# A change to a kernel

A Trainium2 kernel in raw Bass. Each change is traced through the code before it is run; then its result is given, and at the end why.

## The inputs

From the reference program:

~~~python
kernel_name = 'mk_macaron_d1_jaxref_r8_d968ab'
_drawn_inputs = setup_inputs
def setup_inputs(seed: int=0):
    np.random.seed(seed)
    _w = jnp.asarray
    def _L0_attn_setup():
        import jax, jax.numpy as jnp
        import numpy as np
        D_MODEL = 128
        N_HEADS = 4
        N_KV_HEADS = 2
        HEAD_DIM = D_MODEL // N_HEADS
        N_REP = N_HEADS // N_KV_HEADS
        EPS_RMS = 1e-06
        EPS_NORM = 1e-12
        def _rmsnorm(x, w):
            var = jnp.mean(jnp.square(x), axis=-1, keepdims=True)
            return x * jax.lax.rsqrt(var + EPS_RMS) * w
        def _l2norm(x):
            n = jnp.sqrt(jnp.sum(jnp.square(x), axis=-1, keepdims=True))
            return x / jnp.maximum(n, EPS_NORM)
        key = jax.random.key(seed)
        ks = jax.random.split(key, 8)
        B, L = (2, 512)
        s = 0.02
        return {'x': jax.random.normal(ks[0], (B, L, D_MODEL), dtype=jnp.float32), 'norm_w': jnp.ones((D_MODEL,), dtype=jnp.float32), 'Wq': jax.random.normal(ks[1], (D_MODEL, N_HEADS * HEAD_DIM), dtype=jnp.float32) * s, 'Wk': jax.random.normal(ks[2], (D_MODEL, N_KV_HEADS * HEAD_DIM), dtype=jnp.float32) * s, 'Wv': jax.random.normal(ks[3], (D_MODEL, N_KV_HEADS * HEAD_DIM), dtype=jnp.float32) * s, 'Wo': jax.random.normal(ks[4], (N_HEADS * HEAD_DIM, D_MODEL), dtype=jnp.float32) * s, 'gate': jnp.asarray(0.1, dtype=jnp.float32), 'log_temperature': jnp.asarray(np.log(10.0), dtype=jnp.float32)}
    _L0_attn_in = _L0_attn_setup()
    def _L0_ffn_setup():
        import jax, jax.numpy as jnp
        import numpy as np
        DIM = 128
        HIDDEN = 384
        SCALE = 1.0 / 127.0
        def _dequant(w_int, dtype):
            return w_int.astype(dtype) * jnp.asarray(SCALE, dtype)
        key = jax.random.key(seed)
        k_x, k_g, k_u, k_d = jax.random.split(key, 4)
        x = jax.random.normal(k_x, (4, 256, DIM), dtype=jnp.float32)
        w_gate = jax.random.randint(k_g, (HIDDEN, DIM), -127, 128, dtype=jnp.int32)
        w_up = jax.random.randint(k_u, (HIDDEN, DIM), -127, 128, dtype=jnp.int32)
        w_down = jax.random.randint(k_d, (DIM, HIDDEN), -127, 128, dtype=jnp.int32)
        return {'x': x, 'w_gate': w_gate, 'w_up': w_up, 'w_down': w_down}
    _L0_ffn_in = _L0_ffn_setup()
    _d = {'L0_attn_x': _L0_attn_in['x'], 'L0_attn_norm_w': _L0_attn_in['norm_w'], 'L0_attn_Wq': _L0_attn_in['Wq'], 'L0_attn_Wk': _L0_attn_in['Wk'], 'L0_attn_Wv': _L0_attn_in['Wv'], 'L0_attn_Wo': _L0_attn_in['Wo'], 'L0_attn_gate': _L0_attn_in['gate'], 'L0_attn_log_temperature': _L0_attn_in['log_temperature'], 'L0_ffn_w_gate': _L0_ffn_in['w_gate'], 'L0_ffn_w_up': _L0_ffn_in['w_up'], 'L0_ffn_w_down': _L0_ffn_in['w_down']}
    _x0 = _d['L0_attn_x']
    _d['L0_attn_x'] = jax.random.normal(jax.random.fold_in(jax.random.key(seed), 1), (8, 1024, 128), dtype=_x0.dtype)
    del _x0
    return _d
def setup_inputs(seed=0):
    import zlib
    import numpy as np
    out = dict(_drawn_inputs(seed))
    spreads = {'L0_attn_norm_w': (1.0, 0.6)}
    factors = {'L0_attn_Wq': 64.0, 'L0_attn_Wk': 64.0, 'L0_attn_Wv': 64.0, 'L0_attn_Wo': 64.0}
    for name, (base, spread) in spreads.items():
        noise = np.random.default_rng([zlib.crc32(name.encode()), seed]).standard_normal(out[name].shape)
        drawn = base * np.exp(spread * noise) if base else spread * noise
        out[name] = jnp.asarray(drawn.astype(out[name].dtype))
    for name, factor in factors.items():
        out[name] = (out[name] * factor).astype(out[name].dtype)
    return out
~~~

## The kernel

This version passes the check below. Parts that the changes do not touch are left out, as marked.

~~~python
import concourse.bass as bass
from concourse import mybir
from contextlib import ExitStack
dt = mybir.dt
ALU = mybir.AluOpType
ACT = mybir.ActivationFunctionType
AXX = mybir.AxisListType.X
def macaron_kernel(nc, x, norm_w, wq, wk, wv, wo, gate, log_temp, w_gate, w_up, w_down, out):
    f32, f16, bf16, i32 = dt.float32, dt.float16, dt.bfloat16, dt.int32
    P = 128
    B, L, D = x.shape
    HID = w_gate.shape[0]
    NJ = HID // P
    DQ, DK = wq.shape[1], wk.shape[1]
    HD = 32
    NH, NKV = DQ // HD, DK // HD
    NQK = NH + NKV
    TPC = 4
    CH = TPC * P
    NT = B * L // P
    NC = NT // TPC
    TPB = L // P
    QCS = L // CH
    LN_EPS, RMS_EPS, L2_MIN = 1e-5, 1e-6, 1e-12
    QSCALE = 64.0
# ... lines 26 to 29 left out
    with ctx:
        def sb(name, shape, d=f32):
            return ctx.enter_context(nc.sbuf_tensor(name, shape, d))
        def sem(name):
            return ctx.enter_context(nc.semaphore(name))
        X = sb("X", [P, NT, D])
        ident16 = sb("ident16", [P, P], f16)
        ident32 = sb("ident32", [P, P])
        causal = sb("causal", [P, P], bf16)
        ones32 = sb("ones32", [P, HD])
# ... lines 40 to 49 left out
        NQKV = DQ + 2 * DK
# ... lines 51 to 53 left out
        pw = sb("pw", [P, 4])
        ipw = sb("ipw", [P, 4])
        lomax = sb("lomax", [P, 1])
        lo1 = sb("lo1", [1, 1])
        loflag = sb("loflag", [1, 1], i32)
# ... lines 59 to 66 stand in the diff
        lt_t = sb("lt_t", [P, 1])
        bns = sb("bns", [P, TPC, 6])
        MV = [sb(f"MV{i}", [P, TPC, 2]) for i in range(2)]
        RS = [sb(f"RS{i}", [P, TPC]) for i in range(2)]
        XN = sb("XN", [P, TPC, P])
        XS = [sb(f"XS{i}", [P, 2, TPC, P], f16) for i in range(2)]
        XT = [sb(f"XT{i}", [P, 2, CH], f16) for i in range(2)]
        SG = [sb(f"SG{i}", [P, CH]) for i in range(2)]
        H = [sb(f"H{i}", [P, CH]) for i in range(2)]
        HH = [sb(f"HH{i}", [P, NJ, CH], f16) for i in range(2)]
        HL = [sb(f"HL{i}", [P, NJ, CH], f16) for i in range(2)]
        rv = sb("rv", [P, TPC])
        RMS = sb("RMS", [P, TPC])
# ... lines 80 to 94 stand in the diff
        bank = [ctx.enter_context(nc.psum_tensor(f"bank{i}", [P, 2, CH], f32)) for i in range(4)]
        GU = bank[0:2]
# ... lines 97 to 104 stand in the diff
            "w", "wo_in", "one", "wready", "wprep", "wt", "wpe", "kact", "const")]
        (s_stat, s_rstd, s_xn, s_xh, s_xl, s_xp, s_xt, s_gu, s_silu, s_h, s_hh, s_hl, s_dn,
# ... lines 107 to 116 stand in the diff
                step(i, i)
            with eng.Fori(0, (n - head - tail) // 2) as it:
                for u in range(2):
                    step(head + u, it * 2 + (head + u))
            for i in range(n - tail, n):
                step(i, i)
        def tiles(c):
            return X[:, bass.ds(c * TPC, TPC), :] if not isinstance(c, int) else \
                X[:, c * TPC:(c + 1) * TPC, :]
# ... lines 126 to 129 left out
        def ffn_dve(e, ph):
            def stats(k, c):
                if ph == 0:
                    e.wait_ge(s_xin[k % 2], (c - k % 2) * 8 + 16)
                g = c + NC * ph
                if k >= 1 or ph:
                    e.wait_ge(s_stat, 2 * g)
                for t in range(TPC):
                    i = e.bn_stats(bns[:, t, :], tile(c, t))
                i.then_inc(s_stat, 1)
            def aggregate(k, c):
                for t in range(TPC):
                    i = e.bn_aggr(MV[k % 2][:, t, :], bns[:, t, :])
                i.then_inc(s_stat, 1)
            def normalise(k, c):
                g = c + NC * ph
                e.wait_ge(s_rstd, 2 * g + 2)
                if k >= 1 or ph:
                    e.wait_ge(s_xh, g)
                    e.wait_ge(s_xl, g)
                for t in range(TPC):
                    i = e.tensor_scalar(XN[:, t, :], tile(c, t), MV[k % 2][:, t, 0:1],
                                        RS[k % 2][:, t:t + 1], ALU.subtract, ALU.mult)
                i.then_inc(s_xn, 1)
            def xt_out(k, c):
                e.wait_ge(s_xp, c + NC * ph + 1)
                e.tensor_copy(XT[k % 2][:, :, :], XP).then_inc(s_xt, 1)
            def hidden(k, c, j):
                n = (c + NC * ph) * NJ + j
                q = (k * NJ + j) % 2
                e.wait_ge(s_silu, n + 1)
                if (k * NJ + j) >= 2 or ph:
                    e.wait_ge(s_hh, n - 1)
                    e.wait_ge(s_hl, n - 1)
                e.scalar_tensor_tensor(H[q][:, :], SG[q][:, :], k_isilu[:, 0:1], GU[q][:, 1, :],
                                       ALU.mult, ALU.mult).then_inc(s_h, 1)
            def residual(k, c):
                e.wait_ge(s_dn, c + NC * ph + 1)
# ... lines 168 to 195 stand in the diff
                g = c + NC * ph
                e.wait_ge(s_stat, 2 * g + 2)
                if k >= 2 or ph:
                    e.wait_ge(s_xn, g - 1)
                e.tensor_tensor(RS[k % 2][:, :], MV[k % 2][:, :, 1], eps_ln[:, :], ALU.add)\
                    .then_inc(s_rstd, 1)
                e.wait_ge(s_rstd, 2 * g + 1)
                e.tensor_tensor(RS[k % 2][:, :], RS[k % 2][:, :], nhalf[:, 0:TPC], ALU.pow)\
                    .then_inc(s_rstd, 1)
            def x_lo(k, c):
                e.wait_ge(s_xh, c + NC * ph + 1)
                e.tensor_tensor(XS[k % 2][:, 1, :, :], XN[:, :, :], XS[k % 2][:, 0, :, :],
                                ALU.subtract).then_inc(s_xl, 1)
            def h_lo(k, c, j):
                n = (c + NC * ph) * NJ + j
                e.wait_ge(s_hh, n + 1)
# ... lines 212 to 228 stand in the diff
                e.wait_ge(s_xn, g + 1)
                if k >= 2 or ph:
                    e.wait_ge(s_xp, g - 1)
                e.activation(XS[k % 2][:, 0, :, :], XN[:, :, :], ACT.Copy).then_inc(s_xh, 1)
# ... lines 233 to 240 left out
            def h_hi(k, c, j):
                n = (c + NC * ph) * NJ + j
                e.wait_ge(s_h, n + 1)
                if j == 0 and (k >= 2 or ph):
                    e.wait_ge(s_dn, c + NC * ph - 1)
# ... lines 246 to 262 stand in the diff
                e.wait_ge(s_xl, g + 1)
                if k >= 1 or ph:
# ... lines 265 to 270 left out
            def gate_up(k, c, j):
                n = (c + NC * ph) * NJ + j
                q = (k * NJ + j) % 2
                if j == 0:
                    e.wait_ge(s_xt, c + NC * ph + 1)
# ... lines 276 to 283 left out
            def down(k, c):
# ... lines 285 to 288 left out
                for t in range(TPC):
                    passes = [(hp, wp, j) for hp, wp in [(0, 0), (1, 0)] + [(0, 1)] * low
                              for j in range(NJ)]
                    for a, (hp, wp, j) in enumerate(passes):
                        i = e.matmul(DN[k % 2][:, t, :],
                                     (HH, HL)[hp][k % 2][:, j, t * P:(t + 1) * P],
                                     WT[:, wp, 2 * NJ + j, :], start=a == 0,
# ... lines 296 to 327 stand in the diff
        def att_pe(e):
            def scores(k, b, g, hp):
                qc, i = groups[g]
                n = width(g)
                q0 = (qc + 1) * CH - n
                G = b * NG + g
                if k * NG + g >= 1:
                    e.wait_ge(a_exp, 2 * G + hp - 1)
                diag = i >= TPC * qc
                for h in range(2):
                    o = SP_[hp][:, h, 0:n]
                    i_ = e.matmul(o, KT[k % 2][:, hp, i * P:(i + 1) * P],
                                  QT[k % 2][:, 2 * hp + h, q0:q0 + n], start=True, stop=True)
                if diag:
                    for h in range(2):
                        i_ = e.matmul(SP_[hp][:, h, 0:P], ident16[:, :], causal[:, :], start=False,
                                      stop=True, skip_group_check=True)
                i_.then_inc(a_s, 1)
            def weigh(k, b, g):
                qc, i = groups[g]
                n = width(g)
# ... lines 349 to 404 stand in the diff
                for g in range(NG):
                    if g + 1 < NG:
                        scores(k, b, g + 1, 0)
                        scores(k, b, g + 1, 1)
                    elif k + 1 < B:
# ... lines 410 to 423 stand in the diff
                G = b * NG + g
                for hp in range(2):
                    e.wait_ge(a_s, 2 * G + hp + 1)
                    if hp == 0 and k * NG + g >= 2:
# ... lines 428 to 479 stand in the diff
                e.wait_ge(a_stat, 2 * m + 2)
                if not first:
                    e.wait_ge(a_xn, m)
                    e.wait_ge(a_y, m)
                e.tensor_tensor(rv[:, :], MV[0][:, :, 1], eps_ln[:, :], ALU.add).then_inc(a_coef, 1)
                e.wait_ge(a_coef, 5 * m + 1)
                e.tensor_tensor(RMS[:, :], rv[:, :], eps_rms[:, :], ALU.mult).then_inc(a_coef, 1)
                e.wait_ge(a_coef, 5 * m + 2)
                e.tensor_tensor(RMS[:, :], RMS[:, :], MV[0][:, :, 1], ALU.add)
                e.tensor_tensor(rv[:, :], rv[:, :], nhalf[:, 0:TPC], ALU.pow).then_inc(a_coef, 1)
                e.wait_ge(a_coef, 5 * m + 3)
# ... lines 491 to 537 stand in the diff
            def stats(m, c, first=False):
                if not first:
                    e.wait_ge(a_coef, 5 * m)
                    e.wait_ge(a_stat, 2 * m)
# ... lines 542 to 548 stand in the diff
            def normalise(m, c, first=False):
                e.wait_ge(a_rstd, m + 1)
                if not first:
                    e.wait_ge(a_xl, m)
                for t in range(TPC):
# ... lines 554 to 662 stand in the diff
        def _(e):
            e.dma_start(X[:, 0:TPC, :], xt[:, 0:TPC, :]).then_inc(s_xin[0], 16)
# ... lines 665 to 674 left out
            for c in range(NC):
                e.wait_ge(s_res, NC + c + 1)
                e.dma_start(ot[:, c * TPC:(c + 1) * TPC, :], X[:, c * TPC:(c + 1) * TPC, :])\
                    .then_inc(s_out, 16)
            e.wait_ge(s_out, NC * 16)
        @block.gpsimd
        def _(e):
# ... lines 682 to 689 left out
            e.memset(ST[:, :, :, 3, :], 0.0).then_inc(s_const, 1)
# ... lines 691 to 701 left out
        def _(e):
            e.dma_start(qkvo[:, 0:DQ], wq).then_inc(s_wo_in, 16)
# ... lines 704 to 716 left out
        def _(e):
            n = [0]
            def link(i):
                n[0] += 1
                i.then_inc(s_one, 1)
                e.wait_ge(s_one, n[0])
# ... lines 723 to 738 left out
            e.tensor_scalar(m4[:, 3:4], m4[:, 2:3], 2.0, None, ALU.mult).then_inc(s_wprep, 1)
# ... lines 740 to 755 left out
            for r in range(3):
                e.wait_ge(s_wpe, 4 + r)
                lo, hi = 8 * r, min(8 * r + 8, 6 * NJ)
                src = bank[2 + r // 2][:, r % 2, :].bitcast(f16).rearrange("p (j n) -> p j n", n=P)
# ... lines 760 to 763 left out
            link(e.tensor_tensor(QKVO[:, 1, :], qkvo[:, :], QKVO[:, 0, :], ALU.subtract))
            link(e.tensor_scalar(k_silu[:, :], pw[:, 0:1], 1.0 / 127.0, None, ALU.mult))
            link(e.reciprocal(k_isilu[:, :], k_silu[:, :]))
# ... lines 767 to 774 stand in the diff
                .then_inc(s_wready, 1)
            e.wait_ge(s_const, 2)
# ... lines 777 to 780 left out
        def _(e):
# ... lines 782 to 799 left out
            def ffn(ph):
                with e.If(low > 0):
                    ffn_pe(e, ph, 1)
                with e.Else():
                    ffn_pe(e, ph, 0)
# ... lines 805 to 811 stand in the diff
def kernel(**inputs):
    import numpy as _np
# ... lines 814 to 829 left out
~~~

## The check

Each version is built for the chip and then run in the instruction-level simulator with its race detector on. The run must end, and the outputs must be finite and agree with the reference within bounds. A version can fail by a data race, a semaphore race, a deadlock, NaN or inf, wrong values, a read of memory that it has not written, or a refusal by the build. The simulator fills memory that was never written with NaN and refuses most reads of bytes that still belong to an earlier tile. The race detector takes semaphore waits and drains, with what follows from them, as order. Queue order serves between TensorE's matmuls and transposes, except in the row-tile case below; on another engine it does not order a compute instruction's write after an earlier compute instruction's read, whatever the distance. It also counts as data races, when nothing orders them, two engines on one PSUM bank and 32-partition quadrant, reads included; two matmuls from different row tiles of one tiling mode into one bank and quadrant; and two Pool instructions in which different Q7 cores both read or both write the same 16 partitions, the cores being counted from each operand's start partition. A wait on an engine's compute instruction covers its earlier compute instructions. Most reads of SBUF or PSUM bytes last written under another tensor's name are refused, padding included.

## Change 1, to the kernel above

~~~diff
--- before.py
+++ after.py
@@ -59,8 +59,7 @@
         k_silu = sb("k_silu", [P, 1])
         k_isilu = sb("k_isilu", [P, 1])
         k_ffn = sb("k_ffn", [P, 1])
-        k_p2 = sb("k_p2", [P, 1])
-        k_p64 = sb("k_p64", [P, 1])
+        k_lim = sb("k_lim", [P, 1])
         k_exp = sb("k_exp", [P, 1])
         k_wo = sb("k_wo", [P, 1])
         gate_t = sb("gate_t", [P, 1])
@@ -80,15 +79,17 @@
         A1 = sb("A1", [P, TPC])
         B1 = sb("B1", [P, TPC])
         SQ = sb("SQ", [P, TPC, NQK * HD])
-        SS = sb("SS", [P, TPC, NQK])
-        R = sb("R", [P, TPC, NQK])
+        SS = [sb(f"SS{i}", [P, TPC, NQK]) for i in range(2)]
+        R = [sb(f"R{i}", [P, TPC, NQK]) for i in range(2)]
         QN = sb("QN", [P, TPC, NQK, HD])
         ST = sb("ST", [P, TPC, NQK, 4, HD], f16)
         QT = [sb(f"QT{i}", [P, NH, L], f16) for i in range(2)]
         KT = [sb(f"KT{i}", [P, NKV, L], f16) for i in range(2)]
-        V = [sb(f"V{i}", [P, TPB, DK]) for i in range(2)]
+        V = [sb(f"V{i}", [P, TPB, NQKV]) for i in range(2)]
         PT = [sb(f"PT{i}", [P, NH, CH]) for i in range(2)]
+        PVS = sb("PVS", [P, 2, CH])
         RD = sb("RD", [P, CH])
+        bridge = sb("bridge", [P, 1])
         ON = sb("ON", [P, CH])
         OH = sb("OH", [P, CH], f16)
         OL = sb("OL", [P, CH], f16)
@@ -97,8 +98,7 @@
         XP = bank[2][:, 0, :].bitcast(f16).rearrange("p (s n) -> p s n", s=2)
         DN = [bank[3][:, i, :].rearrange("p (t d) -> p t d", t=TPC) for i in range(2)]
         SP_ = bank[0:2]
-        PV = bank[2][:, 0, :]
-        DEN = bank[2][:, 1, :]
+        PVD = bank[2][:, :, :]
         MB = [bank[3][:, i, :] for i in range(2)]
         s_xin = [sem(f"s_xin{i}") for i in range(2)]
         (s_w, s_wo_in, s_one, s_wready, s_wprep, s_wt, s_wpe, s_kact, s_const) = [sem("s_" + n) for n in (
@@ -107,10 +107,10 @@
          s_res, s_out) = [sem("s_" + n) for n in (
             "stat", "rstd", "xn", "xh", "xl", "xp", "xt", "gu", "silu", "h", "hh", "hl", "dn",
             "res", "out")]
-        (a_stat, a_rstd, a_coef, a_xn, a_y, a_xh, a_xl, a_sq, a_ss, a_r, a_hi, a_lo, a_full,
-         a_free, a_s, a_exp, a_pv, a_on, a_oh, a_ol) = [sem("a_" + n) for n in (
-            "stat", "rstd", "coef", "xn", "y", "xh", "xl", "sq", "ss", "r", "hi", "lo",
-            "full", "free", "s", "exp", "pv", "on", "oh", "ol")]
+        (a_stat, a_rstd, a_coef, a_xn, a_y, a_xh, a_xl, a_sq, a_ss, a_r, a_qn, a_hi, a_h2, a_lo, a_full,
+         a_free, a_cp, a_s, a_exp, a_pv, a_pvc, a_rd, a_on, a_oh, a_ol) = [sem("a_" + n) for n in (
+            "stat", "rstd", "coef", "xn", "y", "xh", "xl", "sq", "ss", "r", "qn", "hi", "h2", "lo",
+            "full", "free", "cp", "s", "exp", "pv", "pvc", "rd", "on", "oh", "ol")]
         block = ctx.enter_context(nc.Block())
         def drive(eng, step, n, head, tail):
             for i in range(head):
@@ -168,28 +168,31 @@
                 e.scalar_tensor_tensor(tiles(c), DN[k % 2], k_ffn[:, 0:1], tiles(c),
                                        ALU.mult, ALU.add).then_inc(s_res, 1)
             def step(k, c):
+                if k >= 2:
+                    residual(k - 2, c - 2)
+                if k + 2 < NC:
+                    normalise(k + 2, c + 2)
+                hidden(k, c, 0)
+                hidden(k, c, 1)
+                if k + 3 < NC:
+                    stats(k + 3, c + 3)
                 if k + 1 < NC:
                     xt_out(k + 1, c + 1)
-                hidden(k, c, 0)
-                if k + 2 < NC:
-                    stats(k + 2, c + 2)
-                    e.wait_ge(s_stat, 2 * (c + 2 + NC * ph) + 1)
-                hidden(k, c, 1)
-                if k + 2 < NC:
-                    aggregate(k + 2, c + 2)
+                if k + 3 < NC:
+                    e.wait_ge(s_stat, 2 * (c + 3 + NC * ph) + 1)
                 hidden(k, c, 2)
-                if k + 2 < NC:
-                    normalise(k + 2, c + 2)
-                if k >= 1:
-                    residual(k - 1, c - 1)
-            for c in range(2):
+                if k + 3 < NC:
+                    aggregate(k + 3, c + 3)
+            for c in range(3):
                 stats(c, c)
                 e.wait_ge(s_stat, 2 * (c + NC * ph) + 1)
                 aggregate(c, c)
-                normalise(c, c)
+                if c < 2:
+                    normalise(c, c)
                 if c == 0:
                     xt_out(0, 0)
-            drive(e, step, NC, 2, 2)
+            drive(e, step, NC, 3, 3)
+            residual(NC - 2, NC - 2)
             residual(NC - 1, NC - 1)
         def ffn_pool(e, ph):
             def rstd(k, c):
@@ -212,17 +215,20 @@
                 e.tensor_tensor(HL[k % 2][:, j, :], H[(k * NJ + j) % 2][:, :], HH[k % 2][:, j, :],
                                 ALU.subtract).then_inc(s_hl, 1)
             def step(k, c):
+                if k >= 1:
+                    h_lo(k - 1, c - 1, 2)
                 if k + 2 < NC:
-                    rstd(k + 2, c + 2)
+                    x_lo(k + 2, c + 2)
                 h_lo(k, c, 0)
                 h_lo(k, c, 1)
-                if k + 2 < NC:
-                    x_lo(k + 2, c + 2)
-                h_lo(k, c, 2)
-            for c in range(2):
+                if k + 3 < NC:
+                    rstd(k + 3, c + 3)
+            for c in range(3):
                 rstd(c, c)
-                x_lo(c, c)
-            drive(e, step, NC, 2, 2)
+                if c < 2:
+                    x_lo(c, c)
+            drive(e, step, NC, 3, 3)
+            h_lo(NC - 1, NC - 1, 2)
         def ffn_act(e, ph):
             def x_hi(k, c):
                 g = c + NC * ph
@@ -246,17 +252,19 @@
                 e.activation(HH[k % 2][:, j, :], H[(k * NJ + j) % 2][:, :], ACT.Copy)\
                     .then_inc(s_hh, 1)
             def step(k, c):
+                if k >= 1:
+                    h_hi(k - 1, c - 1, 2)
                 silu(k, c, 0)
+                if k + 2 < NC:
+                    x_hi(k + 2, c + 2)
                 silu(k, c, 1)
                 h_hi(k, c, 0)
                 silu(k, c, 2)
                 h_hi(k, c, 1)
-                if k + 2 < NC:
-                    x_hi(k + 2, c + 2)
-                h_hi(k, c, 2)
             for c in range(2):
                 x_hi(c, c)
-            drive(e, step, NC, 2, 2)
+            drive(e, step, NC, 3, 3)
+            h_hi(NC - 1, NC - 1, 2)
         def ffn_pe(e, ph, low):
             def x_t(k, c):
                 g = c + NC * ph
@@ -296,32 +304,45 @@
                                      stop=a == len(passes) - 1)
                 i.then_inc(s_dn, 1)
             def step(k, c):
-                if k + 1 < NC:
-                    x_t(k + 1, c + 1)
                 for j in range(NJ):
                     gate_up(k, c, j)
+                    if j == 1 and k + 1 < NC:
+                        x_t(k + 1, c + 1)
                 if k >= 1:
                     down(k - 1, c - 1)
             x_t(0, 0)
-            drive(e, step, NC, 2, 2)
+            drive(e, step, NC, 3, 3)
             down(NC - 1, NC - 1)
         groups = [(qc, i) for qc in range(QCS) for i in range(TPC * (qc + 1))]
         NG = len(groups)
-        USES = {1: [("wo", 1)], 2: [("x", 0)], 3: [("qkv", 0, 0), ("qkv", 0, 1)],
-                5: [("t", 0, 0), ("t", 0, 1)], 6: [("t", 0, 2), ("wo", 0)], 7: [("x", 1)],
-                8: [("qkv", 1, 0), ("qkv", 1, 1)], 10: [("t", 1, 0), ("t", 1, 1)],
-                11: [("t", 1, 2)]}
-        order = [u for g in sorted(USES) for u in USES[g]]
-        NU = len(order)
-        assert NU % 2 == 0
-        FIRST = [u for u in order if u[0] != "wo"]
-        BASE = len(FIRST) - 1
-        LAST = [("wo", 1), ("wo", 0)]
-        def misc(b, u, k=0):
-            if b is None:
-                return FIRST.index(u) % 2, FIRST.index(u)
-            q = (LAST if k == B - 1 else order).index(u)
-            return (BASE + q) % 2, b * NU + BASE + q
+        G0 = TPC
+        USES = {2: [("x", 0)], 3: [("qkv", 0, 0), ("qkv", 0, 1), ("x", 1)],
+                4: [("qkv", 1, 0), ("qkv", 1, 1)], 5: [("wo", 1)],
+                7: [("t", 0, 0), ("t", 0, 1)], 8: [("t", 0, 2), ("wo", 0)],
+                10: [("t", 1, 0), ("t", 1, 1)], 11: [("t", 1, 2)]}
+        FIRST = [("x", 0), ("qkv", 0, 0), ("qkv", 0, 1), ("x", 1), ("qkv", 1, 0), ("qkv", 1, 1)] + \
+                [("t", h, j) for h in range(2) for j in range(3)]
+        def uses_in(k, g):
+            return [u for u in USES.get(g, [])
+                    if not (u[0] != "wo" and k == B - 1) and not (u == ("wo", 1) and k == 0)]
+        seq = [(None, u) for u in FIRST] + [(k, u) for k in range(B) for g in range(NG)
+                                            for u in uses_in(k, g)] + [(B, ("wo", 1))]
+        reads = {a_cp: 0, a_free: 0}
+        USE = {}
+        for n, (k, u) in enumerate(seq):
+            s = a_cp if u[0] == "qkv" else a_free
+            reads[s] += 1
+            USE[k, u] = (n, s, reads[s])
+        PER = {a_cp: 4, a_free: 10, a_full: 14}
+        def at_batch(s, k, b, v):
+            return v if k is None or isinstance(b, int) else v + (b - k) * PER[s]
+        def await_full(e, k, b, u):
+            n = USE[k, u][0]
+            e.wait_ge(a_full, at_batch(a_full, k, b, n + 1))
+            return MB[n % 2]
+        def await_read(e, k, b, u):
+            n, s, v = USE[k, u]
+            e.wait_ge(s, at_batch(s, k, b, v))
         def width(g):
             qc, i = groups[g]
             return CH - max(0, i - TPC * qc) * P
@@ -349,56 +370,63 @@
                 G = b * NG + g
                 e.wait_ge(a_exp, 2 * G + 2)
                 if i == 0 and k * QCS + qc >= 1:
-                    e.wait_ge(a_on, b * QCS + qc)
+                    e.wait_ge(a_pvc, b * QCS + qc)
                 done = i >= TPC * qc
                 for h in range(NH):
-                    e.matmul(PV[HD * h:HD * h + HD, CH - n:CH], V[k % 2][:, i, HD * (h // 2):
-                             HD * (h // 2) + HD], PT[g % 2][:, h, 0:n], start=i == 0, stop=done,
-                             skip_group_check=True)
+                    v0 = DQ + DK + HD * (h // 2)
+                    e.matmul(PVD[HD * h:HD * h + HD, 0, CH - n:CH], V[k % 2][:, i, v0:v0 + HD],
+                             PT[g % 2][:, h, 0:n], start=i == 0, stop=done, skip_group_check=True)
                 for h in range(NH):
-                    i_ = e.matmul(DEN[HD * h:HD * h + HD, CH - n:CH], ones32[:, :],
+                    i_ = e.matmul(PVD[HD * h:HD * h + HD, 1, CH - n:CH], ones32[:, :],
                                   PT[g % 2][:, h, 0:n], start=i == 0, stop=done,
                                   skip_group_check=True)
                 i_.then_inc(a_pv, 1)
-            def use(b, q, n, u):
-                if not (isinstance(n, int) and n < 2):
-                    e.wait_ge(a_free, n - 1)
-                if u[0] == "qkv" and u[2] == 0:
-                    e.wait_ge(a_free, n)
+            def use(k, b, u):
+                rb = 0 if k is None else b + 1 if u[0] != "wo" else b - u[1]
+                n = USE[k, u][0]
+                q = n % 2
+                if n >= 2:
+                    pk, pu = seq[n - 2]
+                    if k is None or isinstance(b, int):
+                        await_read(e, pk, pk, pu)
+                    else:
+                        await_read(e, pk, b + (pk - k), pu)
                 m16 = MB[q].bitcast(f16)
                 if u[0] == "x":
-                    m = b * 2 + u[1]
-                    e.wait_ge(a_xl, m + 1)
+                    half = u[1]
+                    e.wait_ge(a_xl, rb * 2 + half + 1)
                     for part in range(2):
                         for t in range(TPC):
                             i_ = e.transpose(m16[:, (part * TPC + t) * P:(part * TPC + t + 1) * P],
-                                             XS[0][:, part, t, :], ident16[:, :])
+                                             XS[half][:, part, t, :], ident16[:, :])
                 elif u[0] == "qkv":
+                    half = u[1]
+                    await_read(e, k, b, ("x", half))
                     for t in range(2):
                         tt = 2 * u[2] + t
-                        o = MB[q][:, t * NQKV:(t + 1) * NQKV]
                         for a, (xp, wp) in enumerate([(0, 0), (1, 0), (0, 1)]):
-                            i_ = e.matmul(o, XT[0][:, xp, tt * P:(tt + 1) * P],
+                            i_ = e.matmul(MB[q][:, t * NQKV:(t + 1) * NQKV],
+                                          XT[half][:, xp, tt * P:(tt + 1) * P],
                                           QKVO[:, wp, 0:NQKV], start=a == 0, stop=a == 2)
                 elif u[0] == "t":
-                    m = b * 2 + u[1]
-                    e.wait_ge(a_lo, m + 1)
+                    e.wait_ge(a_lo, rb * 2 + u[1] + 1)
+                    e.wait_ge(a_h2, rb * 2 + u[1] + 1)
                     for h in range(2):
                         for t in range(TPC):
-                            i_ = e.transpose(m16[:, (h * TPC + t) * P:(h * TPC + t + 1) * P],
-                                             ST[:, t, 2 * u[2] + h, :, :].rearrange("p s d -> p (s d)"),
-                                             ident16[:, :])
+                            i_ = e.transpose(
+                                m16[:, (h * TPC + t) * P:(h * TPC + t + 1) * P],
+                                ST[:, t, 2 * u[2] + h, :, :].rearrange("p s d -> p (s d)"),
+                                ident16[:, :])
                 else:
-                    m = b * 2 + u[1]
-                    e.wait_ge(a_ol, m + 1)
+                    e.wait_ge(a_ol, rb * 2 + u[1] + 1)
                     for t in range(TPC):
                         for a, (o_, wp) in enumerate([(OH, 0), (OL, 0), (OH, 1)]):
                             i_ = e.matmul(MB[q][:, t * P:(t + 1) * P], o_[:, t * P:(t + 1) * P],
                                           QKVO[:, wp, NQKV:], start=a == 0, stop=a == 2)
                 i_.then_inc(a_full, 1)
             for u in FIRST:
-                use(0, *misc(None, u), u)
-            e.wait_ge(a_free, len(FIRST))
+                use(None, None, u)
+            await_read(e, None, None, FIRST[-1])
             scores(0, 0, 0, 0)
             scores(0, 0, 0, 1)
             def step(k, b):
@@ -410,14 +438,10 @@
                         scores(k + 1, b + 1, 0, 0)
                         scores(k + 1, b + 1, 0, 1)
                     weigh(k, b, g)
-                    for u in USES.get(g, []):
-                        if (u[0] != "wo" and k + 1 == B) or (u == ("wo", 1) and k == 0):
-                            continue
-                        rows_of = b + 1 if u[0] != "wo" else b - u[1]
-                        use(rows_of, *misc(b, u, k), u)
+                    for u in uses_in(k, g):
+                        use(k, b, u)
             drive(e, step, B, 1, 1)
-            n = B * NU + BASE - NU + len(LAST)
-            use(B - 1, n % 2, n, ("wo", 1))
+            use(B, B, ("wo", 1))
         def att_act(e):
             def exps(k, b, g):
                 n = width(g)
@@ -428,52 +452,63 @@
                         e.wait_ge(a_pv, G - 1)
                     e.activation(PT[g % 2][:, 2 * hp:2 * hp + 2, 0:n], SP_[hp][:, :, 0:n], ACT.Exp,
                                  scale=k_exp[:, 0:1]).then_inc(a_exp, 1)
-            def x_hi(m):
+            def x_hi(m, half):
                 e.wait_ge(a_xn, m + 1)
-                e.activation(XS[0][:, 0, :, :], XN[:, :, :], ACT.Copy).then_inc(a_xh, 1)
-            def squares(kk, m, b, half):
+                e.activation(XS[half][:, 0, :, :], XN[:, :, :], ACT.Copy).then_inc(a_xh, 1)
+            def qkv_out(kk, m, k, b, half):
                 for c in range(2):
-                    q, n = misc(b, ("qkv", half, c))
-                    e.wait_ge(a_full, n + 1)
-                    v = MB[q].rearrange("p (t n) -> p t n", t=2)
+                    src = await_full(e, k, b, ("qkv", half, c))
                     t0 = half * TPC + 2 * c
-                    e.activation(V[kk % 2][:, t0:t0 + 2, :], v[:, :, DQ + DK:NQKV], ACT.Copy)
-                    e.activation(SQ[:, 2 * c:2 * c + 2, :], v[:, :, 0:DQ + DK], ACT.Square)\
-                        .then_inc(a_sq, 1)
-            def stack_hi(b, half):
-                e.wait_ge(a_free, misc(b, ("qkv", half, 1))[1] + 1)
-                for t in range(TPC):
-                    for s in (0, 1):
-                        e.activation(ST[:, t, 0:NH, s, :], QN[:, t, 0:NH, :], ACT.Copy)
-                    for s in (0, 2):
-                        i = e.activation(ST[:, t, NH:NQK, s, :], QN[:, t, NH:NQK, :], ACT.Copy)
-                i.then_inc(a_hi, 1)
+                    e.activation(V[kk % 2][:, t0:t0 + 2, :], src.rearrange("p (t n) -> p t n", t=2),
+                                 ACT.Copy).then_inc(a_cp, 1)
+                await_read(e, k, b, ("qkv", half, 1))
+                t0 = half * TPC
+                if not (isinstance(m, int) and m < 1):
+                    e.wait_ge(a_ss, 2 * m - 1)
+                e.activation(SQ[:, :, :], V[kk % 2][:, t0:t0 + TPC, 0:DQ + DK], ACT.Square)\
+                    .then_inc(a_sq, 1)
+            def stack_hi(m):
+                e.wait_ge(a_qn, m + 1)
+                e.activation(ST[:, :, :, 0, :], QN[:, :, :, :], ACT.Copy).then_inc(a_hi, 1)
             def o_hi(m):
                 e.wait_ge(a_on, m + 1)
                 e.activation(OH[:, :], ON[:, :], ACT.Copy).then_inc(a_oh, 1)
+            def pv_out(m, G, first=False):
+                e.wait_ge(a_pv, G)
+                if not first:
+                    e.wait_ge(a_on, m)
+                e.activation(PVS[:, :, :], PVD, ACT.Copy).then_inc(a_pvc, 1)
             for half in range(2):
-                x_hi(half)
-                squares(0, half, None, half)
-                stack_hi(None, half)
+                x_hi(half, half)
+            for half in range(2):
+                qkv_out(0, half, None, None, half)
+            for half in range(2):
+                stack_hi(half)
             exps(0, 0, 0)
             def step(k, b):
+                m0 = 2 * (b + 1)
                 for g in range(NG):
+                    if g == 0 and k >= 1:
+                        pv_out(b * 2 - 1, b * NG)
+                    if g == G0:
+                        pv_out(b * 2, b * NG + G0, k == 0)
                     if g + 1 < NG:
                         exps(k, b, g + 1)
                     elif k + 1 < B:
                         exps(k + 1, b + 1, 0)
-                    if g == 0 and k >= 1:
+                    if g == 4 and k >= 1:
                         o_hi(b * 2 - 1)
-                    if g == 4:
+                    if g == 7:
                         o_hi(b * 2)
                     if k + 1 < B:
-                        if g in (1, 5):
-                            x_hi((b + 1) * 2 + (g == 5))
-                        if g in (3, 8):
-                            squares(k + 1, (b + 1) * 2 + (g == 8), b, int(g == 8))
-                        if g in (4, 9):
-                            stack_hi(b, int(g == 9))
+                        if g in (1, 2):
+                            x_hi(m0 + g - 1, g - 1)
+                        if g in (3, 5):
+                            qkv_out(k + 1, m0 + (g == 5), k, b, int(g == 5))
+                        if g in (6, 8):
+                            stack_hi(m0 + (g == 8))
             drive(e, step, B, 1, 1)
+            pv_out(B * 2 - 1, B * NG)
             o_hi(B * 2 - 1)
         def att_pool(e):
             def rstds(m, first):
@@ -491,47 +526,50 @@
                 e.tensor_tensor(RMS[:, :], RMS[:, :], nhalf[:, 0:TPC], ALU.pow).then_inc(a_rstd, 1)
                 e.tensor_tensor(A1[:, :], rv[:, :], one[:, :], ALU.add).then_inc(a_coef, 1)
                 e.tensor_tensor(B1[:, :], rv[:, :], MV[0][:, :, 0], ALU.mult).then_inc(a_coef, 1)
-            def x_lo(m):
+            def x_lo(m, half):
                 e.wait_ge(a_xh, m + 1)
-                e.tensor_tensor(XS[0][:, 1, :, :], XN[:, :, :], XS[0][:, 0, :, :], ALU.subtract)\
-                    .then_inc(a_xl, 1)
-            def norms(m):
+                e.tensor_tensor(XS[half][:, 1, :, :], XN[:, :, :], XS[half][:, 0, :, :],
+                                ALU.subtract).then_inc(a_xl, 1)
+            def norms(m, half):
                 e.wait_ge(a_ss, 2 * m + 2)
-                e.tensor_tensor(R[:, :, :], SS[:, :, :],
+                if not (isinstance(m, int) and m < 2):
+                    e.wait_ge(a_qn, m - 1)
+                e.tensor_tensor(R[half][:, :, :], SS[half][:, :, :],
                                 nhalf[:, :].rearrange("p (t h) -> p t h", t=TPC), ALU.pow)\
                     .then_inc(a_r, 1)
             def stack_lo(m):
                 e.wait_ge(a_hi, m + 1)
-                for t in range(TPC):
-                    e.tensor_tensor(ST[:, t, 0:NH, 2, :], QN[:, t, 0:NH, :], ST[:, t, 0:NH, 0, :],
-                                    ALU.subtract)
-                    i = e.tensor_tensor(ST[:, t, NH:NQK, 1, :], QN[:, t, NH:NQK, :],
-                                        ST[:, t, NH:NQK, 0, :], ALU.subtract)
-                i.then_inc(a_lo, 1)
+                e.tensor_tensor(ST[:, :, 0:NH, 2, :], QN[:, :, 0:NH, :], ST[:, :, 0:NH, 0, :],
+                                ALU.subtract)
+                e.tensor_tensor(ST[:, :, NH:NQK, 1, :], QN[:, :, NH:NQK, :],
+                                ST[:, :, NH:NQK, 0, :], ALU.subtract).then_inc(a_lo, 1)
             def o_lo(m):
                 e.wait_ge(a_oh, m + 1)
                 e.tensor_tensor(OL[:, :], ON[:, :], OH[:, :], ALU.subtract).then_inc(a_ol, 1)
             for half in range(2):
                 rstds(half, half == 0)
-                x_lo(half)
-                norms(half)
-                stack_lo(half)
+                x_lo(half, half)
+            norms(0, 0)
+            norms(1, 1)
+            stack_lo(0)
+            stack_lo(1)
             def step(k, b):
-                for g in range(NG):
-                    if g == 0 and k >= 1:
-                        o_lo(b * 2 - 1)
-                    if g == 4:
-                        o_lo(b * 2)
-                    if k + 1 < B:
-                        m = (b + 1) * 2 + (g >= 5)
-                        if g in (0, 4):
-                            rstds((b + 1) * 2 + (g == 4), False)
-                        if g in (1, 5):
-                            x_lo(m)
-                        if g in (3, 8):
-                            norms(m)
-                        if g in (4, 9):
-                            stack_lo((b + 1) * 2 + (g == 9))
+                m0 = 2 * (b + 1)
+                nxt = k + 1 < B
+                if nxt:
+                    rstds(m0, False)
+                    x_lo(m0, 0)
+                    rstds(m0 + 1, False)
+                    x_lo(m0 + 1, 1)
+                if k >= 1:
+                    o_lo(b * 2 - 1)
+                if nxt:
+                    norms(m0, 0)
+                    norms(m0 + 1, 1)
+                    stack_lo(m0)
+                o_lo(b * 2)
+                if nxt:
+                    stack_lo(m0 + 1)
             drive(e, step, B, 1, 1)
             o_lo(B * 2 - 1)
         def att_dve(e):
@@ -542,7 +580,8 @@
                 for t in range(TPC):
                     i = e.bn_stats(bns[:, t, :], tile(c, t))
                 i.then_inc(a_stat, 1)
-            def aggregate(m):
+                e.wait_ge(a_stat, 2 * m + 1)
+                e.memset(bridge[:, :], 0.0)
                 for t in range(TPC):
                     i = e.bn_aggr(MV[0][:, t, :], bns[:, t, :])
                 i.then_inc(a_stat, 1)
@@ -554,109 +593,103 @@
                     i = e.tensor_scalar(XN[:, t, :], tile(c, t), MV[0][:, t, 0:1],
                                         RMS[:, t:t + 1], ALU.subtract, ALU.mult)
                 i.then_inc(a_xn, 1)
+            def add_norm(m, c):
                 e.wait_ge(a_coef, 5 * m + 5)
                 e.wait_ge(a_xn, m + 1)
                 for t in range(TPC):
                     i = e.tensor_scalar(tile(c, t), tile(c, t), A1[:, t:t + 1], B1[:, t:t + 1],
                                         ALU.mult, ALU.subtract)
                 i.then_inc(a_y, 1)
-            def xt_out(b, half):
-                q, n = misc(b, ("x", half))
-                e.wait_ge(a_full, n + 1)
-                e.tensor_copy(XT[0][:, :, :], MB[q].bitcast(f16).rearrange("p (s n) -> p s n", s=2))\
+            def xt_out(k, b, half):
+                src = await_full(e, k, b, ("x", half))
+                e.tensor_copy(XT[half][:, :, :], src.bitcast(f16).rearrange("p (s n) -> p s n", s=2))\
                     .then_inc(a_free, 1)
-            def sums(m):
-                for c in range(1):
-                    e.wait_ge(a_sq, 2 * m + 2)
-                e.tensor_reduce(SS[:, :, :], SQ[:, :, :].rearrange("p t (h d) -> p t h d", d=HD),
+            def sums(m, half):
+                e.wait_ge(a_sq, m + 1)
+                if not (isinstance(m, int) and m < 2):
+                    e.wait_ge(a_r, m - 1)
+                e.tensor_reduce(SS[half][:, :, :], SQ[:, :, :].rearrange("p t (h d) -> p t h d", d=HD),
                                 AXX, ALU.add).then_inc(a_ss, 1)
                 e.wait_ge(a_ss, 2 * m + 1)
-                e.tensor_scalar(SS[:, :, :], SS[:, :, :], k_p2[:, 0:1], L2_MIN * L2_MIN,
+                e.tensor_scalar(SS[half][:, :, :], SS[half][:, :, :], 1.0 / (QSCALE * QSCALE), k_lim[:, 0:1],
                                 ALU.mult, ALU.max).then_inc(a_ss, 1)
-            def unit(m, b, half):
+            def unit(kk, m, half):
                 e.wait_ge(a_r, m + 1)
-                e.tensor_scalar(R[:, :, :], R[:, :, :], k_p64[:, 0:1], None, ALU.mult)\
-                    .then_inc(a_s2, 1)
-                e.wait_ge(a_s2, m + 1)
-                for c in range(2):
-                    q, n = misc(b, ("qkv", half, c))
-                    v = MB[q].rearrange("p (t n) -> p t n", t=2)
-                    i = e.tensor_tensor(
-                        QN[:, 2 * c:2 * c + 2, :, :],
-                        v[:, :, 0:DQ + DK].rearrange("p t (h d) -> p t h d", d=HD),
-                        R[:, 2 * c:2 * c + 2, :].unsqueeze(3).to_broadcast([P, 2, NQK, HD]),
-                        ALU.mult)
-                    i.then_inc(a_free, 1)
-            def t_out(kk, b, half, j):
-                q, n = misc(b, ("t", half, j))
-                e.wait_ge(a_full, n + 1)
-                src = MB[q].bitcast(f16).rearrange("p (h n) -> p h n", h=2)
+                e.wait_ge(a_lo, m)
+                t0 = half * TPC
+                e.tensor_tensor(
+                    QN[:, :, :, :],
+                    V[kk % 2][:, t0:t0 + TPC, 0:DQ + DK].rearrange("p t (h d) -> p t h d", d=HD),
+                    R[half][:, :, :].unsqueeze(3).to_broadcast([P, TPC, NQK, HD]), ALU.mult)\
+                    .then_inc(a_qn, 1)
+            def stack_hi2(m):
+                e.wait_ge(a_hi, m + 1)
+                e.tensor_copy(ST[:, :, 0:NH, 1, :], ST[:, :, 0:NH, 0, :])
+                e.tensor_copy(ST[:, :, NH:NQK, 2, :], ST[:, :, NH:NQK, 0, :]).then_inc(a_h2, 1)
+            def t_out(kk, k, b, half, j):
+                src = await_full(e, k, b, ("t", half, j)).bitcast(f16)
+                src = src.rearrange("p (h n) -> p h n", h=2)
                 cols = slice(half * CH, half * CH + CH)
                 dst = QT[kk % 2][:, 2 * j:2 * j + 2, cols] if j < 2 else KT[kk % 2][:, :, cols]
                 e.tensor_copy(dst, src).then_inc(a_free, 1)
-            def o_norm(m, G, first=False):
-                e.wait_ge(a_pv, G)
-                e.reciprocal(RD[:, :], DEN).then_inc(a_rd, 1)
-                e.wait_ge(a_rd, m + 1)
+            def o_norm(m, first=False):
+                e.wait_ge(a_pvc, m + 1)
                 if not first:
                     e.wait_ge(a_ol, m)
-                e.tensor_tensor(ON[:, :], PV, RD[:, :], ALU.mult).then_inc(a_on, 1)
-            def wo_out(n_q, n, c):
-                e.wait_ge(a_full, n + 1)
-                e.scalar_tensor_tensor(
-                    tiles(c), MB[n_q].rearrange("p (t d) -> p t d", t=TPC), k_wo[:, 0:1], tiles(c),
-                    ALU.mult, ALU.add).then_inc(a_free, 1)
+                e.reciprocal(RD[:, :], PVS[:, 1, :]).then_inc(a_rd, 1)
+                e.wait_ge(a_rd, m + 1)
+                e.tensor_tensor(ON[:, :], PVS[:, 0, :], RD[:, :], ALU.mult).then_inc(a_on, 1)
+            def wo_out(k, b, u, c):
+                src = await_full(e, k, b, u).rearrange("p (t d) -> p t d", t=TPC)
+                e.scalar_tensor_tensor(tiles(c), src, k_wo[:, 0:1], tiles(c), ALU.mult, ALU.add)\
+                    .then_inc(a_free, 1)
             for half in range(2):
                 stats(half, half, half == 0)
-                e.wait_ge(a_stat, 2 * half + 1)
-                aggregate(half)
                 normalise(half, half, half == 0)
-                xt_out(None, half)
-                sums(half)
-                unit(half, None, half)
+                add_norm(half, half)
+                xt_out(None, None, half)
+            sums(0, 0)
+            sums(1, 1)
+            for half in range(2):
+                unit(0, half, half)
+                stack_hi2(half)
                 for j in range(3):
-                    t_out(0, None, half, j)
+                    t_out(0, None, None, half, j)
             def step(k, b):
                 m0 = (b + 1) * 2
                 nxt = k + 1 < B
-                for g in range(NG):
-                    if g in (0, 3) and nxt:
-                        stats(m0 + (g == 3), m0 + (g == 3))
-                        e.wait_ge(a_stat, 2 * (m0 + (g == 3)) + 1)
-                    if g == 0 and k >= 1:
-                        o_norm(b * 2 - 1, b * NG)
-                    if g == 4:
-                        o_norm(b * 2, b * NG + TPC, k == 0)
-                    if g == 0 and nxt:
-                        aggregate(m0)
-                        normalise(m0, m0)
-                    if g == 1:
-                        if k >= 1:
-                            wo_out(*misc(b, ("wo", 1), k), b * 2 - 1)
-                    if nxt:
-                        if g in (2, 7):
-                            xt_out(b, int(g == 7))
-                        if g in (3, 8):
-                            sums(m0 + (g == 8))
-                        if g in (4, 9):
-                            if g == 4:
-                                aggregate(m0 + 1)
-                            unit(m0 + (g == 9), b, int(g == 9))
-                            if g == 4:
-                                normalise(m0 + 1, m0 + 1)
-                        if g in (5, 10):
-                            t_out(k + 1, b, int(g == 10), 0)
-                            t_out(k + 1, b, int(g == 10), 1)
-                        if g in (6, 11):
-                            t_out(k + 1, b, int(g == 11), 2)
-                    if g == 6:
-                        wo_out(*misc(b, ("wo", 0), k), b * 2)
+                if nxt:
+                    stats(m0, m0)
+                    normalise(m0, m0)
+                    add_norm(m0, m0)
+                    stats(m0 + 1, m0 + 1)
+                    normalise(m0 + 1, m0 + 1)
+                    xt_out(k, b, 0)
+                    add_norm(m0 + 1, m0 + 1)
+                    xt_out(k, b, 1)
+                if k >= 1:
+                    o_norm(b * 2 - 1)
+                if nxt:
+                    sums(m0, 0)
+                    sums(m0 + 1, 1)
+                if k >= 1:
+                    wo_out(k, b, ("wo", 1), b * 2 - 1)
+                if nxt:
+                    unit(k + 1, m0, 0)
+                    stack_hi2(m0)
+                o_norm(b * 2, k == 0)
+                if nxt:
+                    for j in range(3):
+                        t_out(k + 1, k, b, 0, j)
+                    unit(k + 1, m0 + 1, 1)
+                    stack_hi2(m0 + 1)
+                wo_out(k, b, ("wo", 0), b * 2)
+                if nxt:
+                    for j in range(3):
+                        t_out(k + 1, k, b, 1, j)
             drive(e, step, B, 1, 1)
-            o_norm(B * 2 - 1, B * NG)
-            n = B * NU + BASE - NU + len(LAST)
-            wo_out(n % 2, n, B * 2 - 1)
-        a_s2 = sem("a_s2")
-        a_rd = sem("a_rd")
+            o_norm(B * 2 - 1)
+            wo_out(B, B, ("wo", 1), B * 2 - 1)
         def at(v):
             return [[0, P], [1, 1]]
         @block.sync
@@ -767,8 +800,9 @@
             link(e.tensor_scalar(k_ffn[:, :], k_silu[:, :], k_silu[:, 0:1], 0.5 / 127.0, ALU.mult,
                                  ALU.mult))
             link(e.tensor_scalar(k_ffn[:, :], k_ffn[:, :], pw[:, 1:2], None, ALU.mult))
-            link(e.tensor_scalar(k_p2[:, :], pw[:, 2:3], pw[:, 2:3], None, ALU.mult))
-            link(e.tensor_scalar(k_p64[:, :], pw[:, 2:3], QSCALE, None, ALU.mult))
+            link(e.tensor_scalar(k_lim[:, :], ipw[:, 2:3], ipw[:, 2:3], None, ALU.mult))
+            link(e.tensor_scalar(k_lim[:, :], k_lim[:, :], (L2_MIN / QSCALE) ** 2, 1e-37, ALU.mult,
+                                 ALU.max))
             link(e.tensor_scalar(k_wo[:, :], gate_t[:, :], pw[:, 2:3], pw[:, 3:4], ALU.mult, ALU.mult))
             e.wait_ge(s_kact, 1)
             e.tensor_scalar(k_exp[:, :], k_exp[:, :], 1.0 / (QSCALE * QSCALE), None, ALU.mult)\
@@ -805,7 +839,7 @@
             ffn(0)
             e.wait_ge(s_res, NC)
             att_pe(e)
-            e.wait_ge(a_free, B * NU + BASE - NU + len(LAST) + 1)
+            await_read(e, B, B, ("wo", 1))
             ffn(1)
 _INS = ["L0_attn_x", "L0_attn_norm_w", "L0_attn_Wq", "L0_attn_Wk", "L0_attn_Wv", "L0_attn_Wo",
         "L0_attn_gate", "L0_attn_log_temperature", "L0_ffn_w_gate", "L0_ffn_w_up", "L0_ffn_w_down"]
~~~

### Trace

1. Hunks in order.
 - Constants: `k_p2`, `k_p64` become `k_lim`.
 - Buffers: `SS`, `R` doubled; `V` widened to NQKV; `PVS`, `bridge` new.
 - PSUM: `PVD` joins both halves of bank[2].
 - Semaphores: `a_qn`, `a_h2`, `a_cp`, `a_pvc`, `a_rd` added.
 - FFN on DVE, Pool, ACT: work shifted one step; on PE `x_t(k+1)` moves behind `gate_up(k,1)`; all with `drive(…, 3, 3)`.
 - `USES` reordered (`wo 1` from g=1 to g=5), `misc` replaced by `USE`, `await_full`, `await_read`.
 - `weigh`, `use`, `att_act`, `att_pool`, `att_dve` reordered; `XS`/`XT` indexed by half.
 - `k_lim` computed; last PE wait renamed.

2. Sizes: B=8, L=1024, NC=16, QCS=2, NG=12, NJ=3. FFN loop: (16-6)/2 = 5 trips, k=3,4 with c of the same parity; last c is 12, so c+3=15. Tail steps are 13, 14, 15. Attention: 3 trips with k=1,2, tail k=7.

3. Does the FFN shift overwrite `MV` early? `aggregate(k+3)` writes the buffer that `normalise(k+1)` read. `normalise(k+2)` first waits `s_xh` at k+2, and `x_hi(k+1)` waited on `s_xn`. That chain closes it. `RS`: `rstd(k+3)` waits `s_xn` at k+2, which is `normalise(k+1)`.

4. `H`: `hidden(k,1)` needs hh and hl of (k-1,2); ACT and Pool now issue these first in step k. `hidden(k,2)` needs (k,0). `HH`/`HL`: `h_hi(k,0)` waits `s_dn` k-1, reached by `down(k-2)` in PE step k-1; `h_lo` follows through `s_hh`. `XT`: `x_t(k+1)` is issued after `gate_up(k,1)`, so `s_xp` covers the reads by `gate_up(k-1)`. After the tail come `h_hi(15,2)`, `h_lo(15,2)`, `residual(14)`, `residual(15)`. No cycle shows; the waits of `down` are partly left out.

5. `k_lim`: old R = 64p/sqrt(max(ss·p², e²)); new R = 1/sqrt(max(ss/4096, e²/(4096p²))). These are equal if `ipw` holds 1/pw; its writer is left out. The links keep the two DVE writes ordered.

6. Use counts. FIRST gives 8 `a_free` and 4 `a_cp`. Batch 0 has 13 uses (9+4), batches 1 to 6 have 14 (10+4), batch 7 has 2, then one last. `PER` is 4, 10, 14, so the shift by (b-k) is exact, and a predecessor in batch 0 shifts by the same 10. DVE reads in the order x0, x1, wo1, t00–t02, wo0, t10–t12, as `seq` does; ACT reads qkv in order. The counts agree.

7. Is a misc bank refilled early? Use n waits for the read of use n-2, on `a_cp` or `a_free`. Each use has one reader now, so this suffices for the bank.

8. `V`, `SQ`, `SS`, `R`, `QN`: `qkv_out` waits its own `a_cp` before Square and `a_ss` 2m-1 for `SQ`; `sums` waits `a_r` m-1; `norms` waits `a_qn` m-1; `unit` waits `a_lo` m, which follows `a_hi`. Value columns start at DQ+DK=192, as `v0` says. All close.

9. `ST`: slots 0 from ACT, q1/k2 from DVE, q2/k1 from Pool, disjoint bytes; PE waits `a_lo` and `a_h2`. The next `stack_hi` waits `a_qn` from `unit`, issued on DVE after the `t_out` waits of the previous half, so the transposes are done.

10. `PVS`/`PVD`: `pv_out` waits `a_pv` and `a_on`; `weigh` at i=0 waits `a_pvc`. ACT is the only reader of both banks. Cycle question at g=4: `pv_out(2b)` needs `o_norm(2b-1)`, which follows `xt_out(…,1)`; that needs x1 at PE g=3, whose predecessor qkv00 is read by ACT at g=3. This order resolves.

11. What tells PE that `QT`/`KT` of the next batch are written? `scores` itself waits only on `a_exp`. The rest must come from PE's other waits, in `use` or `weigh`. Group 0 reads half 0: t10's wait at g=10 covers t02, before `scores(k+1,…,0)` at g=11. Closed for half 0.

12. Group 4 is (qc=1, i=0), q0=512, so it reads `QT[..., 2*hp+h, 512:1024]`: heads 0,1 from t10 and 2,3 from t11. It is issued in the pass g=3 before that pass's uses. In a middle batch, x0 at g=2 has predecessor t11, so PE has waited for t11. Closed for k=1 to 6; for k=0, `await_read(…, FIRST[-1])` closes it.

13. Batch 7: `uses_in` drops everything but `wo`, so g=0 to 4 contain no use. The first is `wo 1` at g=5, which waits for t11. Last waits before: t12 at k=6, g=11, has predecessor t10, so `a_free` is known only through t10; its `a_lo` and `a_h2` precede `t_out(…,1,*)` on DVE. So nothing direct covers t11 when `scores(7,7,4,1)` is issued.

14. Does another chain cover it? G=88, hp=1: wait `a_exp` 176, that is `exps` of group 3, issued by ACT at g=2. Earlier in ACT's step 7 the only wait on DVE is that of `pv_out(13)`, which waits `a_on` 13: `o_norm(12)`, in DVE step 6 before `t_out(…,1,0)`. `weigh(7,0)` waits `a_pvc` 14, that same `pv_out(13)`. The wait `a_on` 14, which would follow t11, comes only with ACT g=4. No path from DVE's t11 copy reaches this matmul. The old text had `("wo", 1)` at g=1, whose wait did the job.

15. t12 (KT half 1) is read first by group 8; before it `weigh(7,4)` waits `a_pvc` 15, behind `a_on` 14, which DVE raises after t12. That one is covered. So only `QT[1]`, heads 2 and 3, columns 512 to 1023, is exposed.

16. The Trainium skill states that engines run independently and synchronise only through semaphores. DVE's copy into `QT[1]` and PE's read in `scores(7,7,4,1)` lack such order, whatever the timing in one run. No certain earlier failure was found; a data race is the forecast.

Verdict before the run: it fails with a data race (chance of passing: 8 in 100).

### Result

The version failed with a data race.

~~~text
RaceCondition: Single-core race (core 0)
READ(QT1) without proper synchronization with prior op WRITE(QT1) which is DVE instruction #760, but this READ is only synchronized with DVE instructions through #759.
Prior Instruction I-2888 : DVE TensorCopy wait:S[a_full]>=R[DVE_tmp_2885] out=[dt.float16@QT1_set+2560:[[4096, 128], [1024, 2], [1, 512]]] in=[dt.float16@bank3_set+1024:[[2048, 128], [1, 1024]]]  update:S[a_free]++1
Current Instruction I-5976 :  PE Matmult wait:S[a_exp]>=176 out=[dt.float32@bank1_set:[[1024, 128], [1, 512]]] in=[dt.float16@QT1_set+2560:[[4096, 128], [1, 512]], dt.float16@KT1_set+1024:[[2048, 128], [1, 128]]] start_tensor_calc=True stop_tensor_calc=True tile_size=(128, 128) tile_position=(0, 0) 
~~~

## Trying a fix

Steps 13 and 14 found this fault. I-2888, #760, is the t11 copy into `QT1`, offset 2560 being head 2, column 512. I-5976 is `scores(7, 7, 4, 1)` behind `a_exp` 176, which reaches only #759. The last batch needs its own `a_free` wait before group 4; returning `("wo", 1)` to g=1 would undo the reordering.

~~~diff
--- before.py
+++ after.py
@@ -433,4 +433,6 @@
                 for g in range(NG):
                     if g + 1 < NG:
+                        if k == B - 1 and g + 1 == G0:
+                            await_read(e, B - 2, B - 2, ("t", 1, 2))
                         scores(k, b, g + 1, 0)
                         scores(k, b, g + 1, 1)
~~~

The new wait asks for `a_free` 77: 8 from FIRST, 9 from batch 0, 60 from batches 1 to 6. It covers t11 and t12 before group 4. DVE reaches that count in its step 6, needing only PE work up to g=11 of batch 6, so no cycle arises. Later `a_free` increments come from the same DVE queue. The remaining risk is a fault hidden behind this one, in the attention tail or the second FFN. Chance of passing: 85 in 100.

The patched version passed the check.

The run confirms that the wait on `("t", 1, 2)` removes the reported race and that no other fault shows; the patched version was not run on a chip. It cures the fault with one copy more order than t11 needs, so group 4 of batch 7 can no longer overlap t12. In the message, #759 is the t10 copy: PE has that order from the wait of the t12 use in batch 6, while the chain of step 14 from `a_exp` 176 leads to the earlier `o_norm(12)`.

## Why change 1 failed

The deciding rule, from the Trainium skill's overview and the check, is that only semaphores order engines, so a chip is exposed too; whether stale data is read there depends on timing and was not run. In the kernel before change 1 `("wo", 1)` at group 1 waited for `a_free` n−1, which includes t11, before group 4's scores in pass 3.

The trace in hindsight. The trace reached the true cause; steps 12, 13 and 14 decided it and hold. Step 1 has a slip: `a_rd` was not added, since the old kernel already created it further down; it was moved into the tuple, and `a_s2` was dropped. Step 4 left the waits of `down` open and step 5 the writer of `ipw`, both on left-out lines; the patched version keeps these lines and passes the simulator, so neither fails there. Step 5 also leaves out the floor of 1e-37 in `k_lim`, so its two forms of R are equal only where that floor does not decide the maximum. The run does not test step 15, that `("t", 1, 2)` was already covered for group 8, since the new wait now covers it as well; that step rests on the code, where `weigh(7,4)` waits `a_pvc` 15 behind `a_on` 14.

To carry over. When an instruction that carries a wait is moved later or dropped, list which accesses to other buffers relied on that wait, and trace the passes that leave some uses out, such as the last batch here, separately.
